# A change to a kernel

A Trainium2 kernel in raw Bass. Each change is traced through the code before it is run; then its result is given, and at the end why.

## The kernel

This version passes the check below. Parts that the changes do not touch are left out, as marked.

~~~python
from contextlib import ExitStack
import concourse.bass as bass
import numpy as np
from concourse import mybir
F32 = mybir.dt.float32
F32R = mybir.dt.float32r
ACT = mybir.ActivationFunctionType
ALU = mybir.AluOpType
AX = mybir.AxisListType
P = 128
EPS = 1e-5
ROPE_BASE = 10000.0
class Queue:
    def __init__(self, sem):
        self.sem, self.count, self.items = sem, 0, []
    def put(self, make, *tickets, signal=True):
        self.items.append((tickets, make, self.sem if signal else None, 1))
        self.count += 1 if signal else 0
        return (self.sem, self.count) if signal else None
    def dma(self, make, slot, *tickets):
        slot.count += 16
        self.items.append((tickets, make, slot.sem, 16))
        return (slot.sem, slot.count)
    def wait(self, *tickets):
        self.items.append((tickets, None, None, 0))
    def play(self, eng):
        reached = {}
        for tickets, make, sem, step in self.items:
            for ticket in tickets:
                if ticket is not None and reached.get(id(ticket[0]), 0) < ticket[1]:
                    eng.wait_ge(ticket[0], ticket[1])
                    reached[id(ticket[0])] = ticket[1]
            if make is not None:
                ins = make(eng)
                if sem is not None:
                    ins.then_inc(sem, step)
class Slot:
    def __init__(self, sem):
        self.sem, self.count = sem, 0
class Pace:
    def __init__(self):
        self.now, self.waiting = 0.0, []
    def later(self, delay, step):
        self.waiting.append((self.now + delay, len(self.waiting), step))
        self.waiting.sort(key=lambda w: w[0])
    def spend(self, us):
        end = self.now + us
        while self.waiting and self.waiting[0][0] <= end:
            due, _, step = self.waiting.pop(0)
            self.now = max(self.now, due)
            step()
        self.now = end
    def flush(self):
        while self.waiting:
            self.spend(max(0.0, self.waiting[0][0] - self.now))
def block_kernel(nc, x, condT, ctxT, lnT, lnb, attnT, w1T, b1, w2T, b2, cos, sin, pick, ident_in, x1, x2, out):
    B, L, D = x.shape
    HALF = cos.shape[1]
    HD = 2 * HALF
    H = D // HD
    F = b1.shape[1] * P
    KC = D // P
    T = L // P
    HG = H // 2
    FC = F // P
    SCALE = float(HD) ** -0.5
    ROWS = 3 * HD
    MROWS = ROWS + 2 * HG
    VW = HD + 1
    OH = 4
    N_ITEMS = 2 * B
    with ExitStack() as whole:
        def sem(name):
            return whole.enter_context(nc.semaphore(name))
        def keep(name, shape, dt=F32):
            return whole.enter_context(nc.sbuf_tensor(name, shape, dt))
        ident = keep("ident", [P, P])
        gb = keep("gb", [P, 3, 2 * KC, B])
        neg_half = keep("neg_half", [P, 4])
        w_hi, w_lo = (keep(f"w_{part}", [P, 4 * KC, D], F32R) for part in ("hi", "lo"))
        pe, act, dve, pool, sp = (Queue(sem(n)) for n in ("pe_done", "act_done", "dve_done", "pool_done", "sp_done"))
        slots = {}
        pace = Pace()
        def slot(name):
            if name not in slots:
                slots[name] = Slot(sem(name))
            return slots[name]
        def run(queues):
            with nc.Block() as block:
                @block.tensor
                def _(eng):
                    pe.play(eng)
                @block.scalar
                def _(eng):
                    act.play(eng)
                @block.vector
                def _(eng):
                    dve.play(eng)
                @block.gpsimd
                def _(eng):
                    pool.play(eng)
                @block.sync
                def _(eng):
                    sp.play(eng)
# ... lines 105 to 107 left out
        EARLY = 3 * KC
        def hidden_row(k):
            c = k // 2
            if k % 2 == 0:
                return (w1T[:, c * P:(c + 1) * P].rearrange("(k p) f -> p k f", p=P),
                        lambda raw: raw.rearrange("p (k f) -> p k f", k=KC))
            return w2T[c * P:(c + 1) * P, :], lambda raw: raw
        with ExitStack() as stage:
            def sb(name, shape, dt=F32):
                return stage.enter_context(nc.sbuf_tensor(name, shape, dt))
            MATS = ("q", "k", "v", "o")
            NW = 4
            w_raw = sb("w_raw", [P, NW, D])
            ln_b = sb("ln_b", [P, 3, 2 * KC])
            cond_sb = sb("cond_sb", [P, KC, B])
# ... lines 123 to 137 left out
            rope_s = sb("rope_s", [P, D])
            rot_hi, rot_lo = ({m: sb(f"{m}_{part}", [P, KC, L], F32R) for m in "qk"} for part in ("hi", "lo"))
            CH = P // HD
            NG = 3
            qT = sb("qT", [MROWS, NG, HG, L], F32R)
            kT = sb("kT", [MROWS, NG, HG, L], F32R)
            NV = 3
            v_sb = [sb(f"v_sb{i}", [P, T, H, VW]) for i in range(NV)]
            neg_max = [sb(f"neg_max{i}", [P, T, HG]) for i in range(2)]
            max_parts = sb("max_parts", [P, T, 2, HG])
            maxT = sb("maxT", [2 * HG, L], F32R)
            NP = 3
            prob = sb("prob", [P, NP, T, L])
            rden = sb("rden", [P, OH, T])
            o_sb = sb("o_sb", [P, T, D])
            o_hi = sb("o_hi", [P, KC, L], F32R)
            o_lo = sb("o_lo", [P, KC, L], F32R)
            def psum(name, n):
                return stage.enter_context(nc.psum_tensor(name, [P, n, 512], F32))
            ps_s = psum("ps_s", 2)
            ps_t = psum("ps_t", 2)
            ps_o = psum("ps_o", 1)
            NB = 3
            ps_g = psum("ps_g", NB)
            GEMM = 3 * KC * 0.216
            SETTLE = 0.6
            loaded_small = {
                "cond": sp.dma(lambda e: e.dma_start(cond_sb[:, :, :], condT.rearrange("(c p) b -> p c b", p=P)), slot("cond_in")),
                "lnb": sp.dma(lambda e: e.dma_start(ln_b[:, :, :], lnb), slot("lnb_in")),
                "ident": sp.dma(lambda e: e.dma_start(ident[:, :], ident_in), slot("ident_in")),
                "pick": sp.dma(lambda e: e.dma_start(pick_sb[ROWS:MROWS, :], pick), slot("pick_in")),
                "cos": sp.dma(lambda e: e.dma_start(cos_sb[:, :, :], cos.rearrange("(t p) d -> p t d", p=P)), slot("cos_in")),
                "sin": sp.dma(lambda e: e.dma_start(sin_sb[:, :, :, :], sin.rearrange("(t p) s d -> p t s d", p=P)), slot("sin_in")),
            }
            last = {}
            free_banks = [(n, None) for n in range(NB)]
            def take_bank():
                return free_banks.pop(0)
            def give_bank(n, reader):
                free_banks.append((n, reader))
            x_loaded, res_loaded, stored = {}, {}, {}
            def load_x(i):
                layer, b = divmod(i, B)
                src = x if layer == 0 else x1
                x_loaded[i] = sp.dma(lambda e: e.dma_start(xn[:, :, :], src[b].rearrange("(t p) d -> p t d", p=P)),
                                     slot("x_in"), last.get("xn_read"), stored.get((layer - 1, b)))
            def load_res(i):
                layer, b = divmod(i, B)
                src = x if layer == 0 else x1
                res_loaded[i] = sp.dma(lambda e: e.dma_start(res[:, :, :], src[b].rearrange("(t p) d -> p t d", p=P)),
                                       slot("res_in"), stored.get(divmod(i - 1, B)), stored.get((layer - 1, b)))
            gb_ready = {}
            def modulation(n):
                s = {}
                def chunk(c):
                    if c == 0:
                        s["bank"] = take_bank()
                    bank, free = s["bank"]
                    r = 2 * (c % (NW // 2))
                    got = sp.dma(lambda e: e.dma_start(w_raw[:, r:r + 2, :].rearrange("p a d -> p (a d)"), lnT[n, c * P:(c + 1) * P, :]),
                                 slot(f"w_raw_in{r}"), *raw_free[r:r + 2])
                    for m in range(2 * KC):
                        row = w_raw[:, r + m // KC, (m % KC) * P:(m % KC + 1) * P]
                        done = pe.put(lambda e, m=m, row=row: e.matmul(
                            ps_g[:, bank, m * B:(m + 1) * B], row, cond_sb[:, c, :], start=c == 0 and m == 0,
                            stop=c == KC - 1, skip_group_check=True),
                            got, loaded_small["cond"], free, signal=m == 2 * KC - 1)
                    raw_free[r:r + 2] = [done, done]
                    if c == KC - 1:
                        added = dve.put(lambda e: e.tensor_tensor(
                            gb[:, n, :, :], ps_g[:, bank, 0:2 * KC * B].rearrange("p (m b) -> p m b", b=B),
                            ln_b[:, n, :].unsqueeze(2).broadcast_to([P, 2 * KC, B]), ALU.add), done, loaded_small["lnb"])
                        give_bank(bank, added)
                        gb_ready[n] = dve.put(lambda e: e.tensor_scalar(
                            gb[:, n, 0:KC, :], gb[:, n, 0:KC, :], 1.0, None, ALU.add), added)
                for c in range(KC):
                    yield 1.0, lambda c=c: chunk(c)
            raw_free = [None] * NW
            raw_turn = [0]
            row_free = [None] * (4 * KC)
            row_ready = {}
            def load_row(name, row, src, view):
                r = raw_turn[0] % NW
                raw_turn[0] += 1
                got = sp.dma(lambda e: e.dma_start(view(w_raw[:, r, :]), src), slot(f"w_raw_in{r}"), raw_free[r])
                def split():
                    hi = act.put(lambda e: e.activation(w_hi[:, row, :], w_raw[:, r, :], ACT.Copy), got, row_free[row])
                    lo = dve.put(lambda e: e.tensor_tensor(
                        w_lo[:, row, :], w_raw[:, r, :], w_hi[:, row, :].bitcast(F32), ALU.subtract), hi)
                    raw_free[r] = lo
                    row_ready[name] = lo
                return split
            rows_to_load = []
            loading = [0]
            def load_rows():
                while rows_to_load and loading[0] < NW:
                    split = load_row(*rows_to_load.pop(0))
                    loading[0] += 1
                    def finish(split=split):
                        split()
                        loading[0] -= 1
                        load_rows()
                    pace.later(2.5, finish)
            def load_weight(layer, m):
                n = MATS.index(m)
                rows_to_load.extend(((layer, m, c), n * KC + c, attnT[layer, n, c * P:(c + 1) * P, :], lambda raw: raw)
                                    for c in range(KC))
                load_rows()
            ones = [dve.put(lambda e, i=i: e.memset(v_sb[i][:, :, :, HD:VW], 1.0)) for i in range(NV)]
            dve.put(lambda e: e.memset(neg_half[:, :], -0.5))
            group_ready = {}
            weighed_last = {}
            v_ready, v_done = {}, {}
            x_ready, ctx_ready = {}, {}
            stacked = {}
            rot_free = {"q": (), "k": ()}
            stacking = []
            rope_turn = [0]
            rope_free = [None, None]
            def norm(i):
                for t in range(T):
                    seen = dve.put(lambda e, t=t: e.bn_stats(stats[:, t, :], xn[:, t, :]), x_loaded[i])
                for t in range(T):
                    agg = dve.put(lambda e, t=t: e.bn_aggr(mv[:, t, :], stats[:, t, :]), seen)
                shifted = dve.put(lambda e: e.tensor_scalar(rstd_in[:, :], mv[:, :, 1], EPS, None, ALU.add), agg)
                root = pool.put(lambda e: e.tensor_tensor(rstd[:, :], rstd_in[:, :], neg_half[:, 0:T], ALU.pow), shifted)
                def scale():
                    for t in range(T):
                        last["xn"] = dve.put(lambda e, t=t: e.tensor_scalar(
                            xn[:, t, :], xn[:, t, :], mv[:, t, 0:1], rstd[:, t:t + 1], ALU.subtract, ALU.mult), root)
                pace.later(2.5, scale)
            def turn_x(i, half):
                layer, b = divmod(i, B)
                n, free = take_bank()
                for c in range(2):
                    for t in range(T):
                        k = 2 * half + c
                        done = pe.put(lambda e, c=c, t=t, k=k: e.transpose(
                            ps_g[:, n, c * L + t * P:c * L + (t + 1) * P], xn[:, t, k * P:(k + 1) * P], ident[:, :]),
                            last["xn"], loaded_small["ident"], free)
                last["xn_read"] = done
                if half == 1 and i + 1 < N_ITEMS:
                    load_x(i + 1)
                for c in range(2):
                    k = 2 * half + c
                    full = act.put(lambda e, c=c, k=k: e.activation(
                        xT[:, k, :], ps_g[:, n, c * L:(c + 1) * L], ACT.Identity,
                        bias=gb[:, layer, KC + k, b:b + 1], scale=gb[:, layer, k, b:b + 1]),
                        done, gb_ready[layer], last.get("xT"))
                give_bank(n, full)
                ks = slice(2 * half, 2 * half + 2)
                hi = act.put(lambda e: e.activation(x_hi[:, ks, :], xT[:, ks, :], ACT.Copy), full, last.get("x_split"))
                def low():
                    done = dve.put(lambda e: e.tensor_tensor(
                        x_lo[:, ks, :], xT[:, ks, :], x_hi[:, ks, :].bitcast(F32), ALU.subtract), hi)
                    x_ready[i, half] = done
                    if layer == 0:
                        ctx_ready[i, half] = done
                    if half == 1:
                        last["xT"] = done
                pace.later(1.5, low)
            def split_ctx(i):
                b = i % B
                full = sp.dma(lambda e: e.dma_start(xT[:, :, :], ctxT[b].rearrange("(c p) l -> p c l", p=P)), slot("ctx_in"),
                              last["xT"])
                pieces = [slice(2 * half, 2 * half + 2) for half in range(2)]
                def split():
                    his = [act.put(lambda e, ks=ks: e.activation(ctx_hi[:, ks, :], xT[:, ks, :], ACT.Copy), full, last.get("ctx_split"))
                           for ks in pieces]
                    def low():
                        for half, (ks, hi) in enumerate(zip(pieces, his)):
                            ctx_ready[i, half] = dve.put(lambda e, ks=ks: e.tensor_tensor(
                                ctx_lo[:, ks, :], xT[:, ks, :], ctx_hi[:, ks, :].bitcast(F32), ALU.subtract), hi)
                        last["xT"] = ctx_ready[i, 1]
                    pace.later(1.0, low)
                pace.later(2.5, split)
            def project(layer, m, t, hi, lo, ready, after):
                row = MATS.index(m) * KC
                s = {}
                def chunk(c):
                    if c == 0:
                        s["bank"] = take_bank()
                    n, free = s["bank"]
                    for j, (a, w) in enumerate(((hi, w_hi), (hi, w_lo), (lo, w_hi))):
                        done = pe.put(lambda e, a=a, w=w, j=j: e.matmul(
                            ps_g[:, n, :], a[:, c, t * P:(t + 1) * P], w[:, row + c, :],
                            start=c == 0 and j == 0, stop=c == KC - 1 and j == 2),
                            ready(c // 2), row_ready[layer, m, c], free, signal=j == 2)
                    row_free[row + c] = done
                    if c == KC - 1:
                        after(n, done)
                for c in range(KC):
                    yield GEMM / KC, lambda c=c: chunk(c), lambda c=c: (layer, m, c) in row_ready
            def rope_and_turn(i, m, t, n, done):
                r = rope_turn[0] % 2
                rope_turn[0] += 1
                turned_out = rope_c[r]
                free_out = rope_free[r]
                assert free_out != "taken"
                rope_free[r] = "taken"
                dve.put(lambda e: e.tensor_tensor(
                    turned_out[:, :].rearrange("p (h d) -> p h d", d=HALF), ps_g[:, n, :].rearrange("p (h d) -> p h d", d=HALF),
                    cos_sb[:, t, :].unsqueeze(1).broadcast_to([P, 2 * H, HALF]), ALU.mult),
                    done, free_out, loaded_small["cos"])
                rotated = dve.put(lambda e: e.tensor_tensor(
                    rope_s[:, :].rearrange("p (h s d) -> p h s d", s=2, d=HALF),
                    ps_g[:, n, :].rearrange("p (h s d) -> p h s d", s=2, d=HALF)[:, :, ::-1, :],
                    sin_sb[:, t, :, :].unsqueeze(1).broadcast_to([P, H, 2, HALF]), ALU.mult),
                    last.get("rope_s"), loaded_small["sin"])
                give_bank(n, rotated)
                total = pool.put(lambda e: e.tensor_tensor(turned_out[:, :], turned_out[:, :], rope_s[:, :], ALU.add), rotated)
                last["rope_s"] = total
                def turn():
                    if i and stacked.get((i - 1, m), 0) < 2:
                        pace.later(0.5, turn)
                        return
                    b, free = take_bank()
                    for c in range(KC):
                        done = pe.put(lambda e, c=c: e.transpose(
                            ps_g[:, b, c * P:(c + 1) * P], turned_out[:, c * P:(c + 1) * P], ident[:, :]),
                            total, free, signal=c == KC - 1)
                    rope_free[r] = done
                    got = ps_g[:, b, :].rearrange("p (c l) -> p c l", l=P)
                    mine = slice(t * P, (t + 1) * P)
                    hi = act.put(lambda e: e.activation(rot_hi[m][:, :, mine], got, ACT.Copy), done, *rot_free[m])
                    lo = dve.put(lambda e: e.tensor_tensor(
                        rot_lo[m][:, :, mine], got, rot_hi[m][:, :, mine].bitcast(F32), ALU.subtract), hi, *rot_free[m])
                    give_bank(b, lo)
                    if t == T - 1:
                        for g in range(2):
                            stack_set(2 * i + g, m, lo)
                pace.later(2.8, turn)
            def stack_set(G, m, ready):
                dst = qT if m == "q" else kT
                parts = (rot_hi, rot_hi, rot_lo) if m == "q" else (rot_hi, rot_lo, rot_hi)
                chunks = slice((G % 2) * HG // CH, (G % 2 + 1) * HG // CH)
                left = [3 * CH]
                def start(j, s):
                    copied = sp.dma(lambda e: e.dma_start(
                        dst[s * HD:(s + 1) * HD, G % NG, j::CH, :].bitcast(F32),
                        parts[s][m][j * HD:(j + 1) * HD, chunks, :].bitcast(F32)),
                        slot(f"stack_{m}{G % 2}"), ready, weighed_last.get(before(G, j)))
                    left[0] -= 1
                    if not left[0]:
                        group_ready.setdefault(G, []).append(copied)
                        rot_free[m] = (*rot_free[m], copied) if G % 2 else (copied,)
                        stacked[G // 2, m] = stacked.get((G // 2, m), 0) + 1
                for j in range(CH):
                    for s in range(3):
                        stacking.append((G, j, lambda j=j, s=s: start(j, s)))
            def before(G, j):
                return (G - NG) * HG + j + HG - CH
            def stack_some(n):
                stacking.sort(key=lambda entry: entry[:2])
                while n and stacking and (stacking[0][0] < NG or before(*stacking[0][:2]) in weighed_last):
                    stacking.pop(0)[2]()
                    n -= 1
            def qk(i, m, t):
                layer = i // B
                if m == "k" and layer:
                    hi, lo, ready = ctx_hi, ctx_lo, lambda half: ctx_ready[i, half]
                else:
                    hi, lo, ready = x_hi, x_lo, lambda half: x_ready[i, half]
                def after(n, done):
                    rope_and_turn(i, m, t, n, done)
                return project(layer, m, t, hi, lo, ready, after)
            def v(i, t):
                layer = i // B
                hi, lo = (ctx_hi, ctx_lo) if layer else (x_hi, x_lo)
                def after(n, done):
                    v_ready[i] = act.put(lambda e: e.activation(
                        v_sb[i % NV][:, t, :, 0:HD], ps_g[:, n, :].rearrange("p (h d) -> p h d", d=HD), ACT.Copy),
                        done, v_done[i - NV] if i >= NV else None)
                    give_bank(n, v_ready[i])
                    last["x_split"] = last["ctx_split"] = done
                return project(layer, "v", t, hi, lo, lambda half: ctx_ready[i, half], after)
            score_reader = [None, None]
            probT_reader = [None, None]
            prob_reader = [None] * NP
            out_reader = [None]
            max_ready = {}
            o_ready, maxes_read, mixed = {}, {}, {}
            def scores(G, j):
                n = j % 2
                ring = G % NG
                for t in range(T):
                    done = pe.put(lambda e, t=t: e.matmul(
                        ps_s[:, n, t * L:(t + 1) * L], qT[0:ROWS, ring, j, t * P:(t + 1) * P], kT[0:ROWS, ring, j, :],
                        start=True, stop=True), *group_ready[G], score_reader[n], signal=t == T - 1)
                score_reader[n] = dve.put(lambda e: e.tensor_reduce(
                    neg_max[G % 2][:, :, j], ps_s[:, n, :].rearrange("p (t l) -> p t l", l=L), AX.X, ALU.max, negate=True),
                    done, maxes_read.get(G - 2))
                if j == HG - 1:
                    found = score_reader[n]
                    parts = max_parts
                    def halve():
                        hi = dve.put(lambda e: e.tensor_copy(parts[:, :, 0, :].bitcast(F32R), neg_max[G % 2][:, :, :]),
                                     found, last.get("max_parts"))
                        maxes_read[G] = dve.put(lambda e: e.tensor_tensor(
                            parts[:, :, 1, :], neg_max[G % 2][:, :, :], parts[:, :, 0, :], ALU.subtract), hi)
                    pace.later(0.0, halve)
                    pace.later(2.6, lambda: spread_max(G))
            def spread_max(G):
                n, free = take_bank()
                for t in range(T):
                    done = pe.put(lambda e, t=t: e.transpose(
                        ps_g[0:2 * HG, n, t * P:(t + 1) * P], max_parts[:, t, :, :].rearrange("p s h -> p (s h)"), ident[:, :]),
                        maxes_read[G], free, signal=t == T - 1)
                last["max_parts"] = done
                copied = act.put(lambda e: e.activation(maxT[:, :], ps_g[0:2 * HG, n, 0:L], ACT.Copy), done, last.get("maxT"))
                give_bank(n, copied)
                last["maxT"] = max_ready[G] = act.dma(lambda e: e.dma_start(
                    qT[ROWS:MROWS, G % NG, :, :].bitcast(F32),
                    maxT[:, :].bitcast(F32).unsqueeze(1).broadcast_to([2 * HG, HG, L])), slot("max_in"), copied)
            def weigh(G, j):
                n, p = j % 2, (G * HG + j) % NP
                ring = G % NG
                for t in range(T):
                    done = pe.put(lambda e, t=t: e.matmul(
                        ps_t[:, n, t * L:(t + 1) * L], kT[:, ring, j, t * P:(t + 1) * P], qT[:, ring, j, :],
                        start=True, stop=True), max_ready[G], *ones, probT_reader[n], signal=t == T - 1)
                weighed_last[G * HG + j] = done
                probT_reader[n] = act.put(lambda e: e.activation(
                    prob[:, p, :, :].rearrange("p t l -> p (t l)"), ps_t[:, n, :], ACT.Exp, scale=SCALE),
                    done, prob_reader[p])
                return probT_reader[n]
            def mix(G, j, weighed):
                i, g = divmod(G, 2)
                h = g * HG + j
                p = (G * HG + j) % NP
                o = j % OH
                base = o * T * VW
                for t in range(T):
                    for k in range(T):
                        done = pe.put(lambda e, t=t, k=k: e.matmul(
                            ps_o[:, 0, base + t * VW:base + (t + 1) * VW], prob[:, p, k, t * P:(t + 1) * P],
                            v_sb[i % NV][:, k, h, :], start=k == 0, stop=k == T - 1),
                            weighed, v_ready[i], *ones, out_reader[0] if o == 0 else None, signal=(t, k) == (T - 1, T - 1))
                prob_reader[p] = done
                mixed[i] = h + 1
                if h == H - 1:
                    v_done[i] = done
                if o == OH - 1:
                    got = ps_o[:, 0, 0:OH * T * VW].rearrange("p (h t w) -> p h t w", t=T, w=VW)
                    inv = dve.put(lambda e: e.reciprocal(rden[:, :, :], got[:, :, :, HD]), done, out_reader[0])
                    for t in range(T):
                        o_ready[i] = dve.put(lambda e, t=t: e.tensor_tensor(
                            o_sb[:, t, (h - OH + 1) * HD:(h + 1) * HD].rearrange("p (h d) -> p h d", d=HD),
                            got[:, :, t, 0:HD], rden[:, :, t].unsqueeze(2).broadcast_to([P, OH, HD]), ALU.mult),
                            inv, last.get("o_read"))
                    out_reader[0] = o_ready[i]
            o_split_ready = {}
            def turn_o(i, half):
                assert mixed[i] == H
                n, free = take_bank()
                for c in range(2):
                    k = 2 * half + c
                    for t in range(T):
                        done = pe.put(lambda e, c=c, t=t, k=k: e.transpose(
                            ps_g[:, n, c * L + t * P:c * L + (t + 1) * P], o_sb[:, t, k * P:(k + 1) * P], ident[:, :]),
                            o_ready[i], free, signal=(c, t) == (1, T - 1))
                last["o_read"] = done
                ks = slice(2 * half, 2 * half + 2)
                got = ps_g[:, n, :].rearrange("p (c l) -> p c l", l=L)
                hi = act.put(lambda e: e.activation(o_hi[:, ks, :], got, ACT.Copy), done, last.get("o_split"))
                o_split_ready[i, half] = dve.put(lambda e: e.tensor_tensor(
                    o_lo[:, ks, :], got, o_hi[:, ks, :].bitcast(F32), ALU.subtract), hi)
                give_bank(n, o_split_ready[i, half])
            def out_proj(i, t):
                layer, b = divmod(i, B)
                def after(n, done):
                    added = dve.put(lambda e: e.tensor_tensor(res[:, t, :], ps_g[:, n, :], res[:, t, :], ALU.add),
                                    done, res_loaded[i])
                    give_bank(n, added)
                    last["o_split"] = done
                    if t == T - 1:
                        dst = x1 if layer == 0 else x2
                        stored[layer, b] = sp.dma(lambda e: e.dma_start(
                            dst[b].rearrange("(t p) d -> p t d", p=P), res[:, :, :]), slot("x_out"), added)
                return project(layer, "o", t, o_hi, o_lo, lambda half: o_split_ready[i, half], after)
            def first_step(i):
                if i + 2 < N_ITEMS:
                    yield 0.0, lambda: norm(i + 2)
                if i + 1 < N_ITEMS:
                    yield from v(i + 1, 0)
                    for m in "kq":
                        for t in range(T):
                            yield from qk(i + 1, m, t)
                if i == B - 2:
                    yield 0.0, lambda: (load_weight(1, "k"), load_weight(1, "q"))
            def second_step(i):
                if i + 1 < N_ITEMS:
                    yield from v(i + 1, 1)
                if i == B - 2:
                    yield 0.0, lambda: load_weight(1, "v")
                if i == N_ITEMS - 2:
                    yield 0.0, first_hidden_rows
                if i >= 1:
                    yield 0.0, lambda: load_res(i - 1)
                if i + 2 < N_ITEMS:
                    yield 0.43, lambda: turn_x(i + 2, 0)
                if i >= 1:
                    yield 0.43, lambda: turn_o(i - 1, 0), lambda: mixed[i - 1] == H and mixed.get(i, 0) >= 1
                if i + 2 < N_ITEMS:
                    yield 0.43, lambda: turn_x(i + 2, 1)
                if i >= 1:
                    yield 0.43, lambda: turn_o(i - 1, 1)
                if i + 2 < N_ITEMS and i + 2 >= B:
                    yield 0.0, lambda: split_ctx(i + 2), lambda: (i + 2, 1) in x_ready
                if i >= 1:
                    for t in range(T):
                        yield from out_proj(i - 1, t)
                if i == B:
                    yield 0.0, lambda: load_weight(1, "o")
                if i < 2:
                    yield from modulation(i + 1)
            def first_hidden_rows():
                for k in range(EARLY):
                    rows_to_load.append((("ffn", k), k, *hidden_row(k)))
                load_rows()
            def drive(steps):
                for cost, step, *ready in steps:
                    while ready and not ready[0]():
                        pace.spend(0.2)
                    step()
                    pace.spend(cost)
            load_x(0)
            norm(0)
            for _, step in modulation(0):
                step()
            for m in ("k", "q", "v", "o"):
                load_weight(0, m)
            for r in range(NG):
                ones.append(dve.put(lambda e, r=r: e.tensor_copy(
                    kT[ROWS:MROWS, r, :, :], pick_sb[ROWS:MROWS, :].unsqueeze(2).broadcast_to([2 * HG, HG, L])),
                    loaded_small["pick"]))
            pace.spend(3.0)
            for half in range(2):
                turn_x(0, half)
            pace.spend(2.5)
            norm(1)
            for m in "kq":
                for t in range(T):
                    drive(qk(0, m, t))
            for t in range(T):
                drive(v(0, t))
            for half in range(2):
                turn_x(1, half)
            pace.spend(4.0)
            stack_some(2 * 2 * 3 * CH)
            LAG = 3
            N_HEADS_ALL = N_ITEMS * H
            weighed = {}
            def head(n):
                return divmod(n, HG)
            def fill_some(fill, state, goal):
                while fill and state[0] + fill[0][0] / 2 <= goal and (len(fill[0]) < 3 or fill[0][2]()):
                    cost, step = fill.pop(0)[:2]
                    step()
                    pace.spend(cost)
                    state[0] += cost
            for G in range(2 * N_ITEMS):
                i, g = divmod(G, 2)
                fill = list(second_step(i) if g else first_step(i))
                total = sum(f[0] for f in fill)
                state = [0.0]
                for j in range(HG):
                    n = G * HG + j
                    if j == 0:
                        assert len(group_ready[G]) == 2
                    scores(G, j)
                    pace.spend(0.21)
                    stack_some(2)
                    fill_some(fill, state, total * (3 * j + 1) / (3 * HG))
# ... lines 612 to 640 left out
        with ExitStack() as stage:
            def sb(name, shape, dt=F32):
                return stage.enter_context(nc.sbuf_tensor(name, shape, dt))
            U = 4 * P
            UT = U // P
            NU = B * L // U
            more_hi, more_lo = (sb(f"f_w_{part}", [P, 2 * FC - 4 * KC, D], F32R) for part in ("hi", "lo"))
# ... lines 648 to 650 left out
            NR = 4
# ... lines 652 to 664 left out
            NH = 2
# ... lines 666 to 668 left out
            ps_y = stage.enter_context(nc.psum_tensor("ps_y", [P, UT, 512], F32))
            ps_h = stage.enter_context(nc.psum_tensor("ps_h", [P, 2, 512], F32))
            ps_x = stage.enter_context(nc.psum_tensor("ps_x", [P, 2, 512], F32))
# ... lines 672 to 675 left out
            x_loaded, res_loaded = {}, {}
            def load(u, dst, name, *free):
                per = U // L
                return [sp.dma(lambda e, j=j: e.dma_start(
                    dst[:, j * T:(j + 1) * T, :], x2[u * per + j].rearrange("(t p) d -> p t d", p=P)),
                    slot(f"{name}{j}"), *free) for j in range(per)]
# ... lines 682 to 685 left out
            def load_row(k):
                r = k % NR
                src, view = hidden_row(k)
                raw_loaded[k] = sp.dma(lambda e: e.dma_start(view(raw[r][:, :]), src), slot(f"f_raw_in{r}"), f_raw_free[r])
            def split_row(k):
                r = k % NR
                w_h, w_l = place[list(place)[k]]
                hi = act.put(lambda e: e.activation(w_h, raw[r][:, :], ACT.Copy), raw_loaded[k])
                w_ready[list(place)[k]] = f_raw_free[r] = dve.put(
                    lambda e: e.tensor_tensor(w_l, raw[r][:, :], w_h.bitcast(F32), ALU.subtract), hi)
                if k + NR < len(place):
                    load_row(k + NR)
# ... lines 698 to 701 left out
            def norm_unit(u):
                for t in range(UT):
                    dve.put(lambda e, t=t: e.bn_stats(stats[:, t, :], xn[:, t, :]), *x_loaded[u])
                s = (dve.sem, dve.count)
                for t in range(UT):
                    a = dve.put(lambda e, t=t: e.bn_aggr(mv[:, t, :], stats[:, t, :]), s)
                shifted = dve.put(lambda e: e.tensor_scalar(rstd_in[:, :], mv[:, :, 1], EPS, None, ALU.add), a)
                root = pool.put(lambda e: e.tensor_tensor(rstd[:, :], rstd_in[:, :], half_sb[:, :], ALU.pow), shifted, half_set)
                for t in range(UT):
                    state["xn"] = dve.put(lambda e, t=t: e.tensor_scalar(
                        xn[:, t, :], xn[:, t, :], mv[:, t, 0:1], rstd[:, t:t + 1], ALU.subtract, ALU.mult), root)
            def residual(u):
                loaded = load(u, res, "f_res_in", *state["sent"])
                for t in range(UT):
                    res_ready[u] = pool.put(lambda e, t=t: e.tensor_tensor(res[:, t, :], res[:, t, :], b2_sb[:, :], ALU.add),
                                            *loaded, sp_b[1])
# ... lines 718 to 761 left out
            def down(u, c):
# ... lines 763 to 774 left out
                if c == FC - 1:
# ... lines 776 to 781 left out
                    else:
                        sp.wait(*state["sent"])
            norm_unit(0)
            residual(0)
# ... lines 786 to 789 left out
            LAG = 1
# ... lines 791 to 809 left out
def rope_tables(length, half):
    inv_freq = (1.0 / np.float32(ROPE_BASE) ** (np.arange(half, dtype=np.float32) / np.float32(half))).astype(np.float32)
    ang = np.arange(length, dtype=np.float32)[:, None] * inv_freq[None, :]
    cos = np.cos(ang).astype(np.float32)
    sin = np.sin(ang).astype(np.float32)
    return cos, np.ascontiguousarray(np.stack([-sin, sin], 1))
def kernel(x, cond_1024, ctx_1024, L0_xcond_ln1_w, L0_xcond_ln1_b, L0_xcond_ln2_w, L0_xcond_ln2_b,
# ... lines 817 to 821 left out
    B, L, D = a["x"].shape
    half = 16
    cos, sin = rope_tables(L, half)
    ln_w = [a[f"L0_xcond_ln{n}_w"].T for n in (1, 2, 3)]
    ln_b = [a[f"L0_xcond_ln{n}_b"].reshape(-1, P).T for n in (1, 2, 3)]
# ... lines 827 to 829 left out
    arrays = {
# ... lines 831 to 842 left out
        "pick": np.tile(np.eye(D // (2 * half) // 2, dtype=np.float32), (2, 1)),
# ... lines 844 to 847 left out
    ins = [nc.dram_tensor(f"in_{n}", v.shape, mybir.dt.from_np(v.dtype), kind="ExternalInput").ap() for n, v in arrays.items()]
    x1, x2 = (nc.dram_tensor(n, (B, L, D), F32, kind="Internal").ap() for n in ("x_after_self", "x_after_cross"))
    out = nc.dram_tensor("out_y", (B, L, D), F32, kind="ExternalOutput").ap()
# ... lines 851 to 854 left out
~~~

## The check

Each version is built for the chip and then run in the instruction-level simulator with its race detector on. The run must end, and the outputs must be finite and agree with the reference within bounds. A version can fail by a data race, a semaphore race, a deadlock, NaN or inf, wrong values, a read of memory that it has not written, or a refusal by the build. The simulator fills memory that was never written with NaN and refuses most reads of bytes that still belong to an earlier tile.

## Change 1, to the kernel above

~~~diff
--- before.py
+++ after.py
@@ -67,7 +67,8 @@
     ROWS = 3 * HD
     MROWS = ROWS + 2 * HG
     VW = HD + 1
-    OH = 4
+    OH = 2
+    NO = 3
     N_ITEMS = 2 * B
     with ExitStack() as whole:
         def sem(name):
@@ -186,32 +187,6 @@
                 src = x if layer == 0 else x1
                 res_loaded[i] = sp.dma(lambda e: e.dma_start(res[:, :, :], src[b].rearrange("(t p) d -> p t d", p=P)),
                                        slot("res_in"), stored.get(divmod(i - 1, B)), stored.get((layer - 1, b)))
-            gb_ready = {}
-            def modulation(n):
-                s = {}
-                def chunk(c):
-                    if c == 0:
-                        s["bank"] = take_bank()
-                    bank, free = s["bank"]
-                    r = 2 * (c % (NW // 2))
-                    got = sp.dma(lambda e: e.dma_start(w_raw[:, r:r + 2, :].rearrange("p a d -> p (a d)"), lnT[n, c * P:(c + 1) * P, :]),
-                                 slot(f"w_raw_in{r}"), *raw_free[r:r + 2])
-                    for m in range(2 * KC):
-                        row = w_raw[:, r + m // KC, (m % KC) * P:(m % KC + 1) * P]
-                        done = pe.put(lambda e, m=m, row=row: e.matmul(
-                            ps_g[:, bank, m * B:(m + 1) * B], row, cond_sb[:, c, :], start=c == 0 and m == 0,
-                            stop=c == KC - 1, skip_group_check=True),
-                            got, loaded_small["cond"], free, signal=m == 2 * KC - 1)
-                    raw_free[r:r + 2] = [done, done]
-                    if c == KC - 1:
-                        added = dve.put(lambda e: e.tensor_tensor(
-                            gb[:, n, :, :], ps_g[:, bank, 0:2 * KC * B].rearrange("p (m b) -> p m b", b=B),
-                            ln_b[:, n, :].unsqueeze(2).broadcast_to([P, 2 * KC, B]), ALU.add), done, loaded_small["lnb"])
-                        give_bank(bank, added)
-                        gb_ready[n] = dve.put(lambda e: e.tensor_scalar(
-                            gb[:, n, 0:KC, :], gb[:, n, 0:KC, :], 1.0, None, ALU.add), added)
-                for c in range(KC):
-                    yield 1.0, lambda c=c: chunk(c)
             raw_free = [None] * NW
             raw_turn = [0]
             row_free = [None] * (4 * KC)
@@ -243,6 +218,40 @@
                 rows_to_load.extend(((layer, m, c), n * KC + c, attnT[layer, n, c * P:(c + 1) * P, :], lambda raw: raw)
                                     for c in range(KC))
                 load_rows()
+            gb_ready = {}
+            def modulation(n):
+                s = {}
+                def load(c):
+                    r = 2 * (c % (NW // 2))
+                    s["got", c] = sp.dma(lambda e: e.dma_start(
+                        w_raw[:, r:r + 2, :].rearrange("p a d -> p (a d)"), lnT[n, c * P:(c + 1) * P, :]),
+                        slot(f"w_raw_in{r}"), *raw_free[r:r + 2])
+                def start():
+                    assert not loading[0]
+                    for c in range(NW // 2):
+                        load(c)
+                def chunk(c):
+                    if c == 0:
+                        s["bank"] = take_bank()
+                    bank, free = s["bank"]
+                    r = 2 * (c % (NW // 2))
+                    for m in range(2 * KC):
+                        row = w_raw[:, r + m // KC, (m % KC) * P:(m % KC + 1) * P]
+                        done = pe.put(lambda e, m=m, row=row: e.matmul(
+                            ps_g[:, bank, m * B:(m + 1) * B], row, cond_sb[:, c, :], start=c == 0 and m == 0,
+                            stop=c == KC - 1, skip_group_check=True),
+                            s["got", c], loaded_small["cond"], free, signal=m == 2 * KC - 1)
+                    raw_free[r:r + 2] = [done, done]
+                    if c + NW // 2 < KC:
+                        load(c + NW // 2)
+                    if c == KC - 1:
+                        added = dve.put(lambda e: e.tensor_tensor(
+                            gb[:, n, :, :], ps_g[:, bank, 0:2 * KC * B].rearrange("p (m b) -> p m b", b=B),
+                            ln_b[:, n, :].unsqueeze(2).broadcast_to([P, 2 * KC, B]), ALU.add), done, loaded_small["lnb"])
+                        give_bank(bank, added)
+                        gb_ready[n] = dve.put(lambda e: e.tensor_scalar(
+                            gb[:, n, 0:KC, :], gb[:, n, 0:KC, :], 1.0, None, ALU.add), added)
+                return start, [(1.0, lambda c=c: chunk(c)) for c in range(KC)]
             ones = [dve.put(lambda e, i=i: e.memset(v_sb[i][:, :, :, HD:VW], 1.0)) for i in range(NV)]
             dve.put(lambda e: e.memset(neg_half[:, :], -0.5))
             group_ready = {}
@@ -310,8 +319,8 @@
                                 ctx_lo[:, ks, :], xT[:, ks, :], ctx_hi[:, ks, :].bitcast(F32), ALU.subtract), hi)
                         last["xT"] = ctx_ready[i, 1]
                     pace.later(1.0, low)
-                pace.later(2.5, split)
-            def project(layer, m, t, hi, lo, ready, after):
+                pace.later(6.0, split)
+            def project(layer, m, t, hi, lo, ready, after, known=lambda: True):
                 row = MATS.index(m) * KC
                 s = {}
                 def chunk(c):
@@ -327,7 +336,7 @@
                     if c == KC - 1:
                         after(n, done)
                 for c in range(KC):
-                    yield GEMM / KC, lambda c=c: chunk(c), lambda c=c: (layer, m, c) in row_ready
+                    yield GEMM / KC, lambda c=c: chunk(c), lambda c=c: (layer, m, c) in row_ready and known()
             def rope_and_turn(i, m, t, n, done):
                 r = rope_turn[0] % 2
                 rope_turn[0] += 1
@@ -366,7 +375,7 @@
                     if t == T - 1:
                         for g in range(2):
                             stack_set(2 * i + g, m, lo)
-                pace.later(2.8, turn)
+                pace.later(3.4, turn)
             def stack_set(G, m, ready):
                 dst = qT if m == "q" else kT
                 parts = (rot_hi, rot_hi, rot_lo) if m == "q" else (rot_hi, rot_lo, rot_hi)
@@ -410,11 +419,11 @@
                         done, v_done[i - NV] if i >= NV else None)
                     give_bank(n, v_ready[i])
                     last["x_split"] = last["ctx_split"] = done
-                return project(layer, "v", t, hi, lo, lambda half: ctx_ready[i, half], after)
+                return project(layer, "v", t, hi, lo, lambda half: ctx_ready[i, half], after, lambda: (i, 1) in ctx_ready)
             score_reader = [None, None]
             probT_reader = [None, None]
             prob_reader = [None] * NP
-            out_reader = [None]
+            out_reader = [None] * NO
             max_ready = {}
             o_ready, maxes_read, mixed = {}, {}, {}
             def scores(G, j):
@@ -466,26 +475,28 @@
                 h = g * HG + j
                 p = (G * HG + j) % NP
                 o = j % OH
-                base = o * T * VW
+                place = (G * HG + j) // OH % NO
+                first = place * OH * T * VW
+                base = first + o * T * VW
                 for t in range(T):
                     for k in range(T):
                         done = pe.put(lambda e, t=t, k=k: e.matmul(
                             ps_o[:, 0, base + t * VW:base + (t + 1) * VW], prob[:, p, k, t * P:(t + 1) * P],
                             v_sb[i % NV][:, k, h, :], start=k == 0, stop=k == T - 1),
-                            weighed, v_ready[i], *ones, out_reader[0] if o == 0 else None, signal=(t, k) == (T - 1, T - 1))
+                            weighed, v_ready[i], *ones, out_reader[place] if o == 0 else None, signal=(t, k) == (T - 1, T - 1))
                 prob_reader[p] = done
                 mixed[i] = h + 1
                 if h == H - 1:
                     v_done[i] = done
                 if o == OH - 1:
-                    got = ps_o[:, 0, 0:OH * T * VW].rearrange("p (h t w) -> p h t w", t=T, w=VW)
-                    inv = dve.put(lambda e: e.reciprocal(rden[:, :, :], got[:, :, :, HD]), done, out_reader[0])
+                    got = ps_o[:, 0, first:first + OH * T * VW].rearrange("p (h t w) -> p h t w", t=T, w=VW)
+                    inv = dve.put(lambda e: e.reciprocal(rden[:, :, :], got[:, :, :, HD]), done, out_reader[(place - 1) % NO])
                     for t in range(T):
                         o_ready[i] = dve.put(lambda e, t=t: e.tensor_tensor(
                             o_sb[:, t, (h - OH + 1) * HD:(h + 1) * HD].rearrange("p (h d) -> p h d", d=HD),
                             got[:, :, t, 0:HD], rden[:, :, t].unsqueeze(2).broadcast_to([P, OH, HD]), ALU.mult),
                             inv, last.get("o_read"))
-                    out_reader[0] = o_ready[i]
+                    out_reader[place] = o_ready[i]
             o_split_ready = {}
             def turn_o(i, half):
                 assert mixed[i] == H
@@ -526,6 +537,9 @@
                 if i == B - 2:
                     yield 0.0, lambda: (load_weight(1, "k"), load_weight(1, "q"))
             def second_step(i):
+                if i < 2:
+                    start, products = modulation(i + 1)
+                    yield 0.0, start
                 if i + 1 < N_ITEMS:
                     yield from v(i + 1, 1)
                 if i == B - 2:
@@ -534,14 +548,14 @@
                     yield 0.0, first_hidden_rows
                 if i >= 1:
                     yield 0.0, lambda: load_res(i - 1)
+                if i >= 1:
+                    yield 0.43, lambda: turn_o(i - 1, 0), lambda: mixed[i - 1] == H and mixed.get(i, 0) >= 1
                 if i + 2 < N_ITEMS:
                     yield 0.43, lambda: turn_x(i + 2, 0)
                 if i >= 1:
-                    yield 0.43, lambda: turn_o(i - 1, 0), lambda: mixed[i - 1] == H and mixed.get(i, 0) >= 1
+                    yield 0.43, lambda: turn_o(i - 1, 1)
                 if i + 2 < N_ITEMS:
                     yield 0.43, lambda: turn_x(i + 2, 1)
-                if i >= 1:
-                    yield 0.43, lambda: turn_o(i - 1, 1)
                 if i + 2 < N_ITEMS and i + 2 >= B:
                     yield 0.0, lambda: split_ctx(i + 2), lambda: (i + 2, 1) in x_ready
                 if i >= 1:
@@ -550,7 +564,7 @@
                 if i == B:
                     yield 0.0, lambda: load_weight(1, "o")
                 if i < 2:
-                    yield from modulation(i + 1)
+                    yield from products
             def first_hidden_rows():
                 for k in range(EARLY):
                     rows_to_load.append((("ffn", k), k, *hidden_row(k)))
@@ -561,9 +575,12 @@
                         pace.spend(0.2)
                     step()
                     pace.spend(cost)
+                    stack_some(1)
             load_x(0)
             norm(0)
-            for _, step in modulation(0):
+            start, products = modulation(0)
+            start()
+            for _, step in products:
                 step()
             for m in ("k", "q", "v", "o"):
                 load_weight(0, m)
@@ -584,7 +601,8 @@
             for half in range(2):
                 turn_x(1, half)
             pace.spend(4.0)
-            stack_some(2 * 2 * 3 * CH)
+            while stacking and stacking[0][0] == 0:
+                stack_some(1)
             LAG = 3
             N_HEADS_ALL = N_ITEMS * H
             weighed = {}
~~~

### Trace

1. The diff, hunk by hunk.
 - `OH = 4` becomes `OH = 2`, with a new `NO = 3`; this sizes `rden` and the use of `ps_o`.
 - `modulation` moves below `load_weight` and returns `start` plus a list; it touches `w_raw`, `w_raw_in0`, `w_raw_in2` and one `ps_g` bank.
 - `split_ctx` delays its split from 2.5 to 6.0; `project` gains `known`.
 - The `turn` delay goes from 2.8 to 3.4.
 - `v` passes `known` on `(i, 1) in ctx_ready`.
 - `out_reader` becomes a list of `NO`.
 - `mix` uses `place`, `first`, `base`; it touches bank 0 of `ps_o`, `rden` and `o_sb`.
 - `second_step` calls `start` first, yields `products` last, and exchanges the `turn_o`/`turn_x` order.
 - `drive` calls `stack_some(1)`; the prologue drains only group 0 of `stacking`.

2. Shapes. `ps_s[:, n, t * L:(t + 1) * L]` covers 512 columns and the `turn_x` slices `c*L` fill two of them in a bank, so L=256 and T=2. `half = 16` gives HD=32 and VW=33. `ps_g[:, n, :]` viewed as KC chunks of P gives KC=4, D=512, H=16, HG=8. One place is OH*T*VW = 2*2*33 = 132 columns. Three places take 396 of 512 columns, so the last ends at byte 1584 of 2048 in the single bank `ps_o = psum("ps_o", 1)`. No bounds fault. `rden` shrinks and everything still fits.

3. `modulation`. Are the bytes loaded under the right rows? `start` loads c=0 into r=0 and c=1 into r=2. Chunk 0 reads rows 0 and 1, sets `raw_free[0:2]`, then `load(2)` refills them with those tickets. Chunk 1 does the same for c=3; chunks 2 and 3 load nothing. Each refill on `w_raw_in0` waits on matmuls that had waited on the previous 16, so two DMAs never share that slot's count. The first loads wait on `raw_free[r:r + 2]`, which holds the last `lo` of each row.

4. Can `load_row` take a row between `start` and the products? `start` asserts `not loading[0]`. The starts occur at i=0 and i=1; the loads of layer 1 occur at i = B-2 and i = B. B is not printed. With B of 4 or more they do not meet; with B of 2 or 3 they would. The prologue's 16 rows go four at a time at 2.5 each, about 10 us of pace, and the first `second_step` lies after eight heads. No failure follows from printed lines.

5. `split_ctx`. Could `ctx_ready[i, half]` be looked up before `low` sets it? For i in layer 1 the first user is `v(i, 0)`, now gated by `lambda: (i, 1) in ctx_ready`. The `qk` steps follow it in `first_step`, so they inherit the gate. In `drive(v(0,t))`, layer 0 sets `ctx_ready` in `turn_x`'s `low`. The longer delay is absorbed by this gate.

6. The reorder in `second_step`. `turn_o(i-1, 0)` keeps its condition on `mixed`. Both functions take a bank with `take_bank()` and give it back with its reader before returning. `take_bank` hands out the reader ticket, so the banks remain guarded.

7. Stacking. Formerly 48 entries were issued (CH=4, 12 per group and matrix); now only group 0's 24 are forced. Group 1 must be complete by `assert len(group_ready[G]) == 2` at G=1, and `turn` for item 1 waits until `stacked` of item 0 is 2. The printed loop issues 2 per head, 16 in eight heads; other calls may stand in the left-out lines 612 to 640. The assertion `free_out != "taken"` at item 1's q is also nearer. These counts cannot be settled from the printed lines, so a risk remains without a proof.

8. Deadlock. Every ticket is a value returned by an earlier `put` or `dma`, and each queue plays its items in emission order. A wait therefore always points backwards in emission order, and no cycle can form. The new `load` on SP waits on PE work emitted earlier.

9. `mix`, data first. Heads 0 and 1 use place 0, heads 2 and 3 place 1, heads 4 and 5 place 2, heads 6 and 7 place 0 again. Head 6 waits `out_reader[0]`, so the bytes of place 0 are not overwritten early. `rden` is reused by every place: `inv` waits `out_reader[(place - 1) % NO]`, the previous group's last multiply. First trip: `out_reader[2]` is None, which is harmless. Accumulation groups open one after another, so `start` clearing the whole bank's bits harms no unfinished group.

10. `mix`, the bank. Can PE write the bank while DVE reads it? Before, `out_reader[0] if o == 0` held PE until DVE's reads of the whole bank had finished, and the next reads waited on `done`. Now head 2 waits on `out_reader[1]`, which is None. DVE at that time reads place 0 through `reciprocal` and two `tensor_tensor` multiplies, all from bank 0 of `ps_o`, on all 128 partitions. The columns differ, but the bank and quadrants are the same.

11. Does another wait order them? Head 2's mix also waits on `weighed` (ACT's Exp), `v_ready` (ACT), and `*ones` (early). The Exp waits on PE's `weigh` and `prob_reader`, a PE ticket. PE also waits on DVE through `score_reader[n]`, in `scores`: it is the reduce of two heads before. With `LAG = 3`, head 1's mix comes around the loop trip of head 4. The next trips' `scores` wait on the reduces of heads 3 and 4, emitted before or around that mix and, if `scores` precedes `mix` in a trip, ahead of head 1's division on DVE. So they do not cover it. Fill steps may bring in DVE tickets, but none is tied to this division.

12. The middle trip and last trip repeat it. Head 6 waits for place 0's readers from head 1, not for place 2's from head 5, which can still be running. The final group has the same gap towards its predecessor. The Trainium skill (PSUM page) states that TensorE writing and VectorE reading one bank in one quadrant collide even at disjoint columns, and that the guard must be by bank. The printed old code kept that guard for `ps_s`, `ps_t`, `ps_g` and `ps_o`; the change drops it for `ps_o` alone.

13. Weighing. Values, waits and bounds of the moved `modulation` close, save the unprinted B and the stacking counts of step 7. The strongest finding is step 10: PE writes place p+1 while nothing makes DVE finish place p in the same bank. It starts at the first heads and repeats throughout. The forecast is a PSUM bank conflict between PE and DVE on `ps_o`.

Verdict before the run: it fails with a data race (chance of passing: 32 in 100).

### Result

The version failed with a data race.

~~~text
PsumBankConflict: PSUM bank conflict (core 0): PE WRITE(ps_o) and the earlier DVE READ(ps_o) both use PSUM bank 4, partitions 0-31, and nothing orders them: the earlier instruction is DVE instruction #95 and engine PE is only synchronized with DVE instructions through #89.
Prior Instruction I-12769 : DVE TensorTensor out=[dt.float32@o_sb_set+512:[[1024, 128], [1, 64]]] in=[dt.float32@ps_o_set+33:[[512, 128], [66, 2], [1, 32]], dt.float32@rden_set+1:[[4, 128], [2, 2], [0, 32]]] op=AluOpType.mult  update:S[dve_done]++1
Current Instruction I-422 :  PE Matmult wait:S[act_done]>=50 out=[dt.float32@ps_o_set+132:[[512, 128], [1, 33]]] in=[dt.float32@v_sb0_set+66:[[1056, 128], [1, 33]], dt.float32@prob_set+1024:[[1536, 128], [1, 128]]] start_tensor_calc=True stop_tensor_calc=False tile_size=(128, 128) tile_position=(0, 0) 
~~~

## Trying a fix

Step 10 names it: the matmul writes `ps_o` column 132, place 1, after DVE #95 reads offset 33, place 0's second multiply. PE knows DVE only through #89. All eight banks are allotted, so PE must wait for the preceding place's reader.

~~~diff
--- before.py
+++ after.py
@@ -484,5 +484,5 @@
                             ps_o[:, 0, base + t * VW:base + (t + 1) * VW], prob[:, p, k, t * P:(t + 1) * P],
                             v_sb[i % NV][:, k, h, :], start=k == 0, stop=k == T - 1),
-                            weighed, v_ready[i], *ones, out_reader[place] if o == 0 else None, signal=(t, k) == (T - 1, T - 1))
+                            weighed, v_ready[i], *ones, out_reader[(place - 1) % NO] if o == 0 else None, signal=(t, k) == (T - 1, T - 1))
                 prob_reader[p] = done
                 mixed[i] = h + 1
~~~

The preceding place's last multiply is the newest DVE read of the bank, so its ticket also covers the older reader of the reused place. It was emitted earlier, hence no wait cycle. Host pacing, asserts and space stay unchanged. The remaining risk is a hidden fault: with `OH = 2` the first write to `o_sb` for an item comes after two heads, and `turn_o` must precede it. The fill goals make that likely. Chance of passing: 82 in 100.

The patched version passed the check.

The passing run confirms that the new wait orders PE against DVE in the bank; no chip ran the patched version. The wait cures the fault and gives up filling one place while DVE divides the preceding one. "The fill goals make that likely" guesses at the left-out loop.

## Why change 1 failed

The deciding rule is in the PSUM skill page and the message alike: different engines must be ordered per bank and quadrant, not per address. Before the change, `out_reader[0] if o == 0` held PE until DVE had finished reading the whole bank.

On a chip, overlap in time would raise `PSUM_COLLISION` and corrupt data by that page (not run).

The trace in hindsight. Steps 10 and 12 hold and decided it. Step 3 is false in "holds the last `lo` of each row": for `modulation(0)` `raw_free` is `[None] * NW`, and a pair not reloaded since the previous modulation holds PE tickets; the ordering still closes. Step 4's "starts occur at i=0 and i=1" leaves out the prologue's `start()`, where `loading[0]` is 0. Step 11's "head 1's mix comes around the loop trip of head 4" is false: `weigh` needs `max_ready[G]`, which `spread_max` sets only after `scores` has reached `j == HG - 1`. Its conclusion, that no other wait covers the division, stands by the message. The run reached a simulated instruction, so the build's assertions doubted in steps 4 and 7 had held; the patched version keeps those lines and passes.

To carry over. When a change divides one PSUM bank into several independently guarded places, check that every two accesses by different engines to the same bank and 32-partition quadrant, reads and writes alike, are ordered by some chain of waits, whichever columns they touch.
